# A change to a kernel

A Trainium2 kernel in Tile. Each change is traced through the code before it is run; then its result is given, and at the end why.

## The inputs

The reference program's inputs, by name, type and shape:

~~~text
L0_attn_x: float32 [2, 1024, 128]
L0_attn_Wq: float32 [128, 128]
L0_attn_Wk: float32 [128, 128]
L0_attn_Wv: float32 [128, 128]
L0_attn_Wo: float32 [128, 128]
L0_attn_W_down_kv: float32 [128, 32]
L0_attn_W_up_k: float32 [32, 128]
L0_attn_W_up_v: float32 [32, 128]
L0_ffn_router_w: float32 [160, 128]
L0_ffn_expert_bias: float32 [160]
L0_ffn_w_gate: float32 [160, 64, 128]
L0_ffn_w_down: float32 [160, 128, 64]
L0_ffn_w_gate_shared: float32 [64, 128]
L0_ffn_w_down_shared: float32 [128, 64]
L1_attn_M_init: float32 [128, 128]
L1_attn_eta_w: float32 [128]
L1_attn_eta_b: float32 [1]
L1_attn_alpha_w: float32 [128]
L1_attn_alpha_b: float32 [1]
L1_attn_gate_w: float32 [128]
L1_attn_gate_b: float32 [1]
L1_attn_vg_w1: float32 [128, 128]
L1_attn_vg_w2: float32 [128, 128]
L1_ffn_gate_w: float32 [8, 128]
L1_ffn_w13_weight: float32 [8, 512, 128]
L1_ffn_w2_weight: float32 [8, 128, 256]
~~~

## The kernel

This version passes the check below. Parts that the changes do not touch are left out, as marked.

~~~python
from contextlib import ExitStack
import concourse.bass as bass
import concourse.tile as tile
from concourse import mybir
from concourse.masks import make_identity
from concourse._compat import with_exitstack
F32 = mybir.dt.float32
I32 = mybir.dt.int32
AF = mybir.ActivationFunctionType
ALU = mybir.AluOpType
AX = mybir.AxisListType
PSUM = bass.MemoryType.PSUM
P = 128
B, S = 2, 1024
T = B * S
NT = T // P
NB = T // 512
NH, HD, DL = 16, 8, 32
NG = NH // 4
KT = S // P
CLAMP = 10000.0
DECAY = 0.01 * 0.01
SCALE = 1.0 / (128.0**0.5 + 1e-08)
NE, INTER0 = 160, 64
ROUTED_SCALE = 2.5
CH = 64
NCH = S // CH
NE1, INTER1 = 8, 256
EPS = 1e-05
LIMIT = 2000.0
def attention_general(tc, small, xnT, wq_sb, wk_sb, wv_sb, wdn_sb, wuk_sb, wuv_sb, wo_sb,
                      ident, x_sb, ln_stats):
    nc = tc.nc
    with tc.tile_pool(name="gaw", bufs=1) as aw, tc.tile_pool(name="ga2", bufs=2) as a2, \
            tc.tile_pool(name="gps_s", bufs=2, space=PSUM) as ps_s, \
            tc.tile_pool(name="gps_t", bufs=2, space=PSUM) as ps_t, \
            tc.tile_pool(name="gps_o", bufs=1, space=PSUM) as ps_o, \
            tc.tile_pool(name="gps_m", bufs=1, space=PSUM) as ps_m:
        NF = 2 * S - P
        dec = aw.tile([P, NF], F32, tag="dec", name="dec")
        nc.gpsimd.iota(dec, pattern=[[-1, NF]], base=S - P, channel_multiplier=1,
                       allow_small_or_imprecise_dtypes=True)
        nc.scalar.activation(dec, dec, AF.Abs)
        nc.scalar.activation(dec, dec, AF.Exp, scale=-DECAY)
        for b in range(B):
            qT = aw.tile([P, NG, S], F32, tag="qT", name=f"qT_{b}")
            kT = aw.tile([P, NG, S], F32, tag="kT", name=f"kT_{b}")
            vv = aw.tile([P, KT, NG * P], F32, tag="vv", name=f"vv_{b}")
            for blk in range(2):
                cols = slice(b * S + blk * 512, b * S + (blk + 1) * 512)
                own = slice(blk * 512, (blk + 1) * 512)
                for g in range(NG):
                    pq = ps_t.tile([P, 512], F32, tag="t", name="pq")
                    nc.tensor.matmul(pq, wq_sb[:, g, :], xnT[:, cols], start=True, stop=True)
                    nc.scalar.mul(qT[:, g, own], pq, SCALE)
                pkv = ps_m.tile([P, 512], F32, tag="m", name="pkv")
                nc.tensor.matmul(pkv, wk_sb, xnT[:, cols], start=True, stop=False)
                nc.tensor.matmul(pkv, wv_sb, xnT[:, cols], start=False, stop=True)
                kvT = a2.tile([P, 512], F32, tag="kvT", name="kvT")
                nc.vector.tensor_copy(kvT, pkv)
                pl = ps_m.tile([DL, 512], F32, tag="m", name="pl")
                nc.tensor.matmul(pl, wdn_sb, kvT, start=True, stop=True)
                latT = a2.tile([DL, 512], F32, tag="latT", name="latT")
                nc.vector.tensor_copy(latT, pl)
                for g in range(NG):
                    pk = ps_t.tile([P, 512], F32, tag="t", name="pk")
                    nc.tensor.matmul(pk, wuk_sb[:, g, :], latT, start=True, stop=True)
                    nc.vector.tensor_copy(kT[:, g, own], pk)
                for i in range(4):
                    pv = ps_t.tile([P, 512], F32, tag="t", name="pv")
                    nc.tensor.matmul(pv, latT[:, i * P : (i + 1) * P], wuv_sb, start=True, stop=True)
                    nc.scalar.copy(vv[:, 4 * blk + i, :], pv)
            def scores(qt, h, rs):
                g, j = divmod(h, 4)
                rows = slice(32 * j, 32 * j + 32)
                sc = ps_s.tile([P, S], F32, tag="s", name="sc")
                for kb in range(2):
# ... lines 78 to 80 left out
                e = a2.tile([P, S], F32, tag="e", name="e", bufs=3)
                nc.vector.tensor_scalar(e, sc, -CLAMP, CLAMP, ALU.max, ALU.min)
                m = small.tile([P, 1], F32, tag="m", name="m")
# ... lines 84 to 86 left out
                nm = small.tile([P, 1], F32, tag="nm", name="nm")
                nc.gpsimd.tensor_scalar(nm, m, -1.0, None, ALU.mult)
                nc.scalar.activation(e, e, AF.Exp, bias=nm, accum_out=rs[:, h : h + 1])
                return e
            def turned(e):
                et = a2.tile([P, KT, P], F32, tag="et", name="et", bufs=5)
                for c in range(2):
                    pt = ps_t.tile([P, 4, P], F32, tag="t", name="pt_e")
                    for i in range(4):
                        kt = 4 * c + i
                        nc.tensor.transpose(pt[:, i, :], e[:, kt * P : (kt + 1) * P], ident)
                    nc.scalar.copy(et[:, 4 * c : 4 * c + 4, :], pt)
                return et
            def values(g, o_ps, ets):
                for kt in range(KT):
                    for j in range(4):
                        c = (4 * g + j) * 32
                        nc.tensor.matmul(o_ps[32 * j : 32 * j + 32, g, :], vv[:, kt, c : c + 32],
                                         ets[j][:, kt, :], start=(kt == 0), stop=(kt == KT - 1))
            def projected(qt, o_ps, rs):
                t = b * KT + qt
                ri = small.tile([P, NH], F32, tag="ri", name="ri")
                nc.vector.reciprocal(ri, rs)
                rb = a2.tile([P, NH, 32], F32, tag="rb", name="rb", bufs=1)
                nc.gpsimd.tensor_copy(rb, ri.unsqueeze(2).to_broadcast([P, NH, 32]))
                pr = ps_m.tile([P, NG, P], F32, tag="m", name="pr")
                for g in range(NG):
                    nc.tensor.transpose(pr[:, g, :], rb[:, 4 * g : 4 * g + 4, :], ident)
                r_sb = a2.tile([P, NG, P], F32, tag="r_sb", name="r_sb", bufs=1)
                nc.scalar.copy(r_sb, pr)
                oT = a2.tile([P, NG, P], F32, tag="oT", name="oT")
                nc.vector.tensor_mul(oT, o_ps, r_sb)
                po = ps_m.tile([P, P], F32, tag="m", name="po")
                for g in range(NG):
                    nc.tensor.matmul(po, oT[:, g, :], wo_sb[:, g, :],
                                     start=(g == 0), stop=(g == NG - 1))
                nc.vector.tensor_add(x_sb[:, t, :], x_sb[:, t, :], po)
                ln_stats(t)
            todo = [(qt, h) for qt in range(KT) for h in range(NH)]
            state = {}
            es = {}
            for n in range(len(todo) + 1):
                if n < len(todo):
                    qt, h = todo[n]
                    if h == 0:
                        state[qt] = (ps_o.tile([P, NG, P], F32, tag="o", name="o_ps"),
                                     small.tile([P, NH], F32, tag="rs", name="rs"), [])
                    es[n] = scores(qt, h, state[qt][1])
                if n > 0:
                    qt, h = todo[n - 1]
                    o_ps, rs, ets = state[qt]
                    ets.append(turned(es.pop(n - 1)))
                    if h % 4 == 3:
                        values(h // 4, o_ps, ets[-4:])
                    if h == NH - 1:
                        projected(qt, o_ps, rs)
def attention_bounded(tc, small, xnT, wq_sb, wkc, wvc, wo_sb, ident, x_sb, ln_stats):
    nc = tc.nc
    with tc.tile_pool(name="bw", bufs=1) as bw, tc.tile_pool(name="bk", bufs=1) as bk, \
            tc.tile_pool(name="bv", bufs=2) as bv, tc.tile_pool(name="bq", bufs=4) as bq, \
            tc.tile_pool(name="be", bufs=4) as be, tc.tile_pool(name="bo", bufs=2) as bo, \
            tc.tile_pool(name="ps_a", bufs=2, space=PSUM) as ps_a, \
            tc.tile_pool(name="ps_b", bufs=3, space=PSUM) as ps_b, \
            tc.tile_pool(name="ps_v", bufs=1, space=PSUM) as ps_v, tc.manual_schedule():
        def btile(shape, name):
            return bw.tile(shape, F32, tag=name, name=name)
        oh8 = btile([P, 1], "oh8")
        nc.vector.tensor_reduce(oh8, ident[:, HD::32], AX.X, ALU.add)
        c_p = btile([P, 1], "c_p")
        nc.vector.tensor_scalar(c_p, oh8, -DECAY, DECAY, ALU.mult, ALU.add)
        c_n = btile([P, 1], "c_n")
        nc.vector.tensor_scalar(c_n, oh8, DECAY, -DECAY, ALU.mult, ALU.add)
        pos = be.tile([P, S], F32, tag="e", name="pos")
        nc.gpsimd.iota(pos, pattern=[[1, S]], base=0, channel_multiplier=0,
                       allow_small_or_imprecise_dtypes=True)
        up = btile([P, S], "up")
        nc.scalar.activation(up, pos, AF.Exp, scale=c_p)
        dn = btile([P, S], "dn")
        nc.scalar.activation(dn, pos, AF.Exp, scale=c_n)
        low = btile([P, P], "low")
        nc.gpsimd.memset(low, 1.0)
        nc.gpsimd.affine_select(low, low, [[1, P]], ALU.is_ge, 0.0, base=0, channel_multiplier=-1)
        upp = btile([P, P], "upp")
        nc.vector.tensor_scalar(upp, low, -1.0, 1.0, ALU.mult, ALU.add)
        mpad = [btile([P, 4, 4, 32], f"mpad{i}") for i in range(2)]
        for m in mpad:
            nc.gpsimd.memset(m, 0.0)
        vvs = [bv.tile([P, KT, NH, 16], F32, tag="vv", name=f"vv{b}") for b in range(B)]
        for vv in vvs:
            nc.gpsimd.memset(vv, 0.0)
            nc.gpsimd.memset(vv[:, :, :, HD : HD + 1], 1.0)
        o_ps = ps_v.tile([P, 512], F32, tag="v", name="o_ps")
        nc.vector.memset(o_ps, 0.0)
        units = [(b, qb, g) for b in range(B) for qb in range(2) for g in range(NG)]
        kl, ku = {}, {}
        ql, qu, mp, es, bs, oT, os, ris = {}, {}, {}, {}, {}, {}, {}, {}
        def pair(name):
            return ps_a.tile([P, 2, 512], F32, tag="a", name=name)
        def keys(b, g):
            kl[b, g] = bk.tile([P, S], F32, tag=f"kl{g}", name=f"kl{b}{g}")
            ku[b, g] = bk.tile([P, S], F32, tag=f"ku{g}", name=f"ku{b}{g}")
            pk = pair("pk")
            for blk in range(2):
                nc.tensor.matmul(pk[:, blk, :], wkc[:, g, :],
                                 xnT[:, b * S + blk * 512 : b * S + (blk + 1) * 512],
                                 start=True, stop=True)
            pk = pk.rearrange("p a b -> p (a b)")
            if b == 0:
                nc.vector.scalar_tensor_tensor(kl[b, g], pk, oh8, up, ALU.add, ALU.mult)
                nc.vector.scalar_tensor_tensor(ku[b, g], pk, oh8, dn, ALU.add, ALU.mult)
            else:
                raw = bq.tile([P, S], F32, tag="kraw", name="kraw", bufs=1)
                nc.scalar.activation(raw, pk, AF.Identity, bias=oh8)
                nc.gpsimd.tensor_mul(kl[b, g], raw, up)
                nc.gpsimd.tensor_mul(ku[b, g], raw, dn)
        def values(b):
            pv = pair("pv")
            for i in range(KT):
                t = b * KT + i
                nc.tensor.matmul(pv[:, i // 4, (i % 4) * P : (i % 4 + 1) * P],
                                 xnT[:, t * P : (t + 1) * P], wvc, start=True, stop=True)
            for h in range(2):
                nc.scalar.copy(vvs[b][:, 4 * h : 4 * h + 4, :, 0:HD],
                               pv[:, h, :].rearrange("p (a h d) -> p a h d", a=4, d=HD))
        def queries(u, pq):
            b, qb, g = units[u]
            own = slice(qb * 512, (qb + 1) * 512)
            nc.tensor.matmul(pq, wq_sb[:, g, :], xnT[:, b * S + qb * 512 : b * S + (qb + 1) * 512],
                             start=True, stop=True)
            ql[u] = bq.tile([P, 512], F32, tag="ql", name="ql")
            qu[u] = bq.tile([P, 512], F32, tag="qu", name="qu")
            if u < 2:
                nc.vector.scalar_tensor_tensor(ql[u], pq, SCALE, dn[:, own], ALU.mult, ALU.mult)
                nc.vector.scalar_tensor_tensor(qu[u], pq, SCALE, up[:, own], ALU.mult, ALU.mult)
            else:
                raw = bq.tile([P, 512], F32, tag="raw", name="qraw", bufs=1)
                nc.scalar.mul(raw, pq, SCALE)
                nc.gpsimd.tensor_mul(ql[u], raw, dn[:, own])
                nc.gpsimd.tensor_mul(qu[u], raw, up[:, own])
            mp[u] = bq.tile([P, 4, 4, 2], F32, tag="mp", name="mp")
        def shift(u, pm):
            pad = mpad[u % 2]
            nc.vector.tensor_reduce(pad[:, :, :, HD], mp.pop(u), AX.X, ALU.max, negate=True)
            for i in range(4):
                nc.tensor.transpose(pm[:, i * P : (i + 1) * P],
                                    pad[:, i, :, :].rearrange("p a b -> p (a b)"), ident)
            ms = bq.tile([P, 512], F32, tag="ms", name="ms", bufs=1)
            nc.scalar.copy(ms, pm)
            nc.gpsimd.tensor_add(ql[u], ql[u], ms)
            nc.gpsimd.tensor_add(qu[u], qu[u], ms)
        def largest(u, i, half):
            b, qb, g = units[u]
            qt, kb = divmod(i, 2)
            qs = slice(qt * P, (qt + 1) * P)
            lo = min(max(4 * qb + qt + 1 - 4 * kb, 0), 4) * P
            sa = pair("sa")
            todo = []
            for q, k, a, z in ((ql, kl, 0, lo), (qu, ku, lo, 512)):
                for j in range(2):
                    if a < z:
                        rows = slice(64 * half + 32 * j, 64 * half + 32 * j + 32)
                        todo.append((sa[:, j, a:z], q[u][rows, qs],
                                     k[b, g][rows, kb * 512 + a : kb * 512 + z]))
            return todo, lambda: nc.vector.tensor_reduce(
                mp[u][:, qt, 2 * half : 2 * half + 2, kb], sa, AX.X, ALU.max)
        def tile_of(u, k):
            other = 6 if units[u][1] == 0 else 2
            return None if k == other else k - (k > other)
        def exps(u, k, half):
            b, qb, g = units[u]
            kt = tile_of(u, k)
            if half == 0:
                es[u, k] = be.tile([P, 4, 512], F32, tag="e", name="e")
            e = es[u, k]
            ps = [ps_b.tile([P, 512], F32, tag="b", name="sb") for _ in range(2)]
            if kt is None:
                parts = [(ku, qu, 4 * qb + r, r * P, r * P + P) for r in range(4)]
            else:
                a = min(max(kt - 4 * qb, 0), 4) * P
                parts = [(ku, qu, kt, 0, a), (kl, ql, kt, a, 512)]
            todo = []
            for k_, q_, t, a, z in parts:
                for j in range(2):
                    if a < z:
                        rows = slice(64 * half + 32 * j, 64 * half + 32 * j + 32)
                        todo.append((ps[j][:, a:z], k_[b, g][rows, t * P : (t + 1) * P],
                                     q_[u][rows, a:z]))
            def after():
                for j in range(2):
                    nc.scalar.activation(e[:, 2 * half + j, :], ps[j], AF.Exp)
                if kt is None:
                    for j in range(2 * half, 2 * half + 2):
                        ev = e[:, j, :].rearrange("p (r c) -> p r c", c=P)
                        nc.gpsimd.tensor_mul(ev, ev, upp.unsqueeze(1).to_broadcast([P, 4, P]))
                elif half == 1 and 0 <= kt - 4 * qb < 4:
                    r = kt - 4 * qb
                    ev = e[:, :, r * P : (r + 1) * P]
                    nc.gpsimd.tensor_mul(ev, ev, low.unsqueeze(1).to_broadcast([P, 4, P]))
            return todo, after
        def both(*work):
            work = [w for w in work if w]
            for n in range(0, max((len(w[0]) for w in work), default=0), 2):
                for w in work:
                    for out, lhs, rhs in w[0][n : n + 2]:
                        nc.tensor.matmul(out, lhs, rhs, start=True, stop=True)
            for w in work:
                w[1]()
        def product(u, k, half):
            b, qb, g = units[u]
            kt = tile_of(u, k)
            e = es[u, k] if half == 0 else es.pop((u, k))
            for r in range(2 * half, 2 * half + 2) if kt is None else (None,):
                cols = slice(half * 256, half * 256 + 256) if r is None else slice(r * P, r * P + P)
                for j in range(4):
                    nc.tensor.matmul(o_ps[32 * j : 32 * j + 16, cols],
                                     vvs[b][:, kt if r is None else 4 * qb + r, 4 * g + j, :],
                                     e[:, j, cols], start=(k == 0 and half == 0), stop=(k == 8),
                                     skip_group_check=True)
            if half == 1 and k == 8:
                os[u] = bo.tile([P, 512], F32, tag="o", name="o")
                nc.scalar.copy(os[u], o_ps)
        def sums(u, pd):
            ps = pd[:, 0:16]
            for i in range(4):
                nc.tensor.matmul(ps[:, 4 * i : 4 * i + 4], os[u][:, i * P : (i + 1) * P],
                                 ident[:, HD::32], start=True, stop=True)
            ri = bo.tile([P, 16], F32, tag="ri", name="ri")
            nc.vector.reciprocal(ri, ps)
            ris[u] = bo.tile([P, 16, 32], F32, tag="rb", name="rb", bufs=1)
            nc.gpsimd.tensor_copy(ris[u], ri.unsqueeze(2).to_broadcast([P, 16, 32]))
        def divided(u, pd):
            b, qb, g = units[u]
            for i in range(4):
                nc.tensor.matmul(pd[:, i * P : (i + 1) * P],
                                 ris[u][:, 4 * i : 4 * i + 4, :].rearrange("p a b -> p (a b)"),
                                 ident, start=True, stop=True)
            oT[g] = bo.tile([P, 512], F32, tag=f"oT{g}", name=f"oT{g}", bufs=1)
            nc.vector.tensor_mul(oT[g], os[u], pd)
        def projected(u, po):
            b, qb, g = units[u]
            for i in range(4):
                for k in range(NG):
                    nc.tensor.matmul(po[:, i * P : (i + 1) * P], oT[k][:, i * P : (i + 1) * P],
                                     wo_sb[:, k, :], start=(k == 0), stop=(k == NG - 1))
            t = b * KT + 4 * qb
            nc.vector.tensor_add(x_sb[:, t : t + 4, :], x_sb[:, t : t + 4, :],
                                 po.rearrange("p (a b) -> p a b", a=4))
            for i in range(4):
                ln_stats(t + i)
        LEAD, N, U = 11, 9, len(units)
        for g in range(NG):
            keys(0, g)
        first = pair("pq01")
        for u in range(2):
            queries(u, first[:, u, :])
        end = N * U
        for s in range(-LEAD, end + 3):
            v, i = divmod(s + LEAD, N)
            u, k = divmod(s, N)
            turn = v < U and i < 8
            both(exps(*divmod(s - 1, N), 1) if 0 <= s - 1 < end else None,
                 largest(v, i, 0) if turn else None)
            if 0 <= s - 3 < end:
                product(*divmod(s - 3, N), 1)
            if i == 8 and v < U:
                one = pair("one")
                if v + 2 < U:
                    queries(v + 2, one[:, 0, :])
                if u > 0:
                    sums(u - 1, one[:, 1, :])
            both(exps(u, k, 0) if 0 <= s < end else None,
                 largest(v, i, 1) if turn else None)
            if 0 <= s - 2 < end:
                product(*divmod(s - 2, N), 0)
            if i == 8 and v < U:
                two = pair("two")
                shift(v, two[:, 0, :])
                if u > 0:
                    divided(u - 1, two[:, 1, :])
            if i == 3 and v in (0, 7):
                values(v // 7)
            if k == 4 and 5 <= u < 5 + NG:
                keys(1, u - 5)
            if i == 4 and u - 2 >= 0 and units[u - 2][2] == NG - 1:
                projected(u - 2, pair("po")[:, 0, :])
        for u in range(U - 2, U):
# ... lines 373 to 377 left out
def model(ctx, tc, x, wq, wk, wv, wo, wdown, wupk, wupv, rw, ebias, wg, wd, wgs, wds,
          m0, etaalpha, eta_b, alpha_b, gw, gate_b, vg1, vg2, gw1, w13, w2, out):
    nc = tc.nc
    const = ctx.enter_context(tc.tile_pool(name="const", bufs=1))
    def cst(shape, name):
        return const.tile(shape, F32, tag=name, name=name)
    def load(ap, shape, name):
        w = cst(shape, name)
        nc.sync.dma_start(w, ap)
        return w
    x_sb = cst([P, NT, P], "x_sb")
    xr = x.rearrange("(n p) d -> p n d", p=P)
    for i in range(4):
        nc.sync.dma_start(x_sb[:, 4 * i : 4 * i + 4, :], xr[:, 4 * i : 4 * i + 4, :])
    ident = cst([P, P], "ident")
    make_identity(nc, ident)
    ones = cst([P, P], "ones")
    nc.gpsimd.memset(ones, 1.0)
    eps_t = cst([P, 1], "eps_t")
    nc.gpsimd.memset(eps_t, EPS)
    mv = cst([P, NT, 2], "mv")
    rstd = cst([P, NT], "rstd")
    small = ctx.enter_context(tc.tile_pool(name="small", bufs=4))
    def ln_stats(t):
        st = small.tile([P, 6], F32, tag="st", name=f"st_{t}")
        nc.vector.bn_stats(st, x_sb[:, t, :])
        nc.vector.bn_aggr(mv[:, t, :], st)
    def ln_rstd():
        nc.scalar.activation(rstd, mv[:, :, 1], AF.Sqrt, bias=eps_t)
        nc.vector.reciprocal(rstd, rstd)
    def ln_block(psum, xnT, blk, xn_of):
        pt = psum.tile([P, 4, P], F32, tag="m", name="pt")
        for i in range(4):
            t = 4 * blk + i
            xn = xn_of(t)
            nc.vector.tensor_scalar(xn, x_sb[:, t, :], mv[:, t, 0:1], rstd[:, t : t + 1],
                                    ALU.subtract, ALU.mult)
            nc.tensor.transpose(pt[:, i, :], xn, ident)
        nc.scalar.copy(xnT[:, blk * 512 : (blk + 1) * 512], pt.rearrange("p a b -> p (a b)"))
    for t in range(NT):
        ln_stats(t)
    ln_rstd()
    l0w = ExitStack()
    wgp = l0w.enter_context(tc.tile_pool(name="wgp", bufs=1))
    wg_sb = wgp.tile([P, NE * INTER0], F32, tag="wg", name="wg_sb")
    with tc.tile_pool(name="aw", bufs=1) as aw:
        def aload(ap, shape, name):
            w = aw.tile(shape, F32, tag=name, name=name)
            nc.sync.dma_start(w, ap)
            return w
# ... lines 428 to 450 left out
        xnT = aw.tile([P, T], F32, tag="xnT", name="xnT")
        wkc = aw.tile([P, NG, P], F32, tag="wkc", name="wkc")
        wvc = aw.tile([P, P], F32, tag="wvc", name="wvc")
        with tc.tile_pool(name="a0", bufs=2) as a0, \
                tc.tile_pool(name="ps_0", bufs=2, space=PSUM) as ps_0:
            wkv = a0.tile([P, P], F32, tag="wkv", name="wkv")
            nc.vector.tensor_add(wkv, wk_sb, wv_sb)
            pw = ps_0.tile([P, P], F32, tag="m", name="pw")
            nc.tensor.transpose(pw, wkv, ident)
            wkvT = a0.tile([P, P], F32, tag="wkvT", name="wkvT")
            nc.vector.tensor_copy(wkvT, pw)
            pw1 = ps_0.tile([DL, P], F32, tag="m", name="pw1")
            nc.tensor.matmul(pw1, wdn_sb, wkvT, start=True, stop=True)
            w1T = a0.tile([DL, P], F32, tag="w1T", name="w1T")
            nc.vector.tensor_copy(w1T, pw1)
            pwk = ps_0.tile([P, NG * P], F32, tag="m", name="pwk")
            nc.tensor.matmul(pwk, w1T, wuk_sb.rearrange("p a b -> p (a b)"), start=True, stop=True)
            nc.vector.tensor_copy(wkc.rearrange("p a b -> p (a b)"), pwk)
            pwv = ps_0.tile([P, P], F32, tag="m", name="pwv")
            nc.tensor.matmul(pwv, w1T, wuv_sb.rearrange("p (h c) -> p h c", c=32)[:, :, 0:HD],
                             start=True, stop=True)
            nc.vector.tensor_copy(wvc, pwv)
            sqw = a0.tile([P, NG * P], F32, tag="sqw", name="sqw")
            nn = a0.tile([P, 2, NH], F32, tag="nn", name="nn")
# ... lines 475 to 479 left out
            pn = ps_0.tile([P, 2 * NH], F32, tag="m", name="pn_w")
            nc.tensor.matmul(pn, ones, nn.rearrange("p a b -> p (a b)"), start=True, stop=True)
            n1 = a0.tile([1, 2 * NH], F32, tag="n1", name="n1")
            nc.vector.tensor_copy(n1, pn[0:1, :])
            n2 = a0.tile([1, NH], F32, tag="n2", name="n2")
            nc.vector.tensor_mul(n2, n1[:, 0:NH], n1[:, NH : 2 * NH])
            nc.vector.tensor_scalar(n2, n2, (LIMIT / (SCALE * P)) ** 2, None, ALU.is_lt)
            fl = aw.tile([1, 1], I32, tag="fl", name="fl")
            nc.vector.tensor_reduce(fl, n2, AX.X, ALU.min)
            for blk in range(NB):
                ln_block(ps_0, xnT, blk, lambda t: a0.tile([P, P], F32, tag="xn", name=f"xn_{t}"))
        flag = nc.values_load(fl[0:1, 0:1], min_val=0, max_val=1,
                              skip_runtime_bounds_check_because="the result of a comparison")
        with tc.If(flag > 0) as cond:
            attention_bounded(tc, small, xnT, wq_sb, wkc, wvc, wo_sb, ident, x_sb, ln_stats)
        with cond.Else():
            attention_general(tc, small, xnT, wq_sb, wk_sb, wv_sb, wdn_sb, wuk_sb, wuv_sb, wo_sb,
                              ident, x_sb, ln_stats)
    with tc.tile_pool(name="fw", bufs=1) as fw, tc.tile_pool(name="f2", bufs=2) as f2, \
            tc.tile_pool(name="f3", bufs=3) as f3, tc.tile_pool(name="fs", bufs=3) as fs, \
            tc.tile_pool(name="f1", bufs=1) as f1, \
            tc.tile_pool(name="fd", bufs=1, space=bass.MemoryType.DRAM) as fd, \
            tc.tile_pool(name="ps_g", bufs=4, space=PSUM) as ps_g, \
            tc.tile_pool(name="ps_o", bufs=1, space=PSUM) as ps_o, \
            tc.tile_pool(name="ps_s", bufs=3, space=PSUM) as ps_s:
        def ftile(shape, name):
            return fw.tile(shape, F32, tag=name, name=name)
        def side(shape, name):
            return ps_s.tile(shape, F32, tag="s", name=name)
# ... lines 509 to 514 left out
        cD = fd.tile([NE, T], F32, tag="cD", name="cD")
        cD1 = fd.tile([NE1, T], F32, tag="cD1", name="cD1")
        def of_block(a, i):
            a = a.rearrange("p (b k) c -> p b k c", b=B)
            return a[:, :, 2 * i : 2 * i + 2, :]
        def tiles(i):
            return [b * KT + 2 * i + k for b in range(B) for k in range(2)]
        def normalized(i, xn, xnT):
            r = fs.tile([P, B, 2], F32, tag="rb", name="rb")
            nc.scalar.activation(r, of_block(mv, i)[:, :, :, 1], AF.Sqrt, bias=eps_t)
            nc.vector.reciprocal(r, r)
            yield
            pt = side([P, 4, P], "pt")
            for j, t in enumerate(tiles(i)):
                nc.vector.tensor_scalar(xn[:, j, :], x_sb[:, t, :], mv[:, t, 0:1],
                                        r[:, j // 2, j % 2 : j % 2 + 1], ALU.subtract, ALU.mult)
                nc.tensor.transpose(pt[:, j, :], xn[:, j, :], ident)
                if j == 1:
                    yield
            nc.scalar.copy(xnT, pt.rearrange("p a b -> p (a b)"))
            yield
        x0T = {}
        parts = ((0, P), (P, NE - P))
        def route0(i):
            xn = f1.tile([P, 4, P], F32, tag="xn0", name="xn0")
            x0T[i] = f2.tile([P, 512], F32, tag="x0T", name="x0T")
            yield from normalized(i, xn, x0T[i])
            pr = f1.tile([P, 4, NE], F32, tag="pr", name="pr_f")
# ... lines 543 to 553 left out
            m8 = fs.tile([P, 4, 8], F32, tag="m8", name="m8")
            sm = fs.tile([P, 4], F32, tag="sm", name="sm")
            rep = f1.tile([P, 4, NE], F32, tag="rep", name="rep")
# ... lines 557 to 561 left out
            nc.vector.tensor_reduce(sm, m8, AX.X, ALU.add)
            nc.vector.tensor_scalar(sm, sm, 1e-09, None, ALU.add)
            nc.vector.reciprocal(sm, sm)
            yield
# ... lines 566 to 569 left out
            for h, (e0, n) in enumerate(parts):
                pc = side([P, 4, P], "pc")
                for j in range(4):
                    nc.tensor.transpose(pc[:n, j, :], rep[:, j, e0 : e0 + n], ident)
                cT = f1.tile([P, 512], F32, tag=f"cT{h}", name=f"cT{h}")
                nc.scalar.copy(cT[:n], pc[:n].rearrange("p a b -> p (a b)"))
                nc.sync.dma_start(cD[e0 : e0 + n, i * 512 : (i + 1) * 512], cT[:n])
                yield
        AHEAD = 8
        NP = NE // 2
        def added(i, o_ps):
            o_sb = f1.tile([P, 512], F32, tag="o_sb", name="o_sb")
            nc.scalar.copy(o_sb, o_ps)
            pt = side([P, B, 2, P], "pt_o")
            for j in range(4):
                nc.tensor.transpose(pt[:, j // 2, j % 2, :], o_sb[:, j * P : (j + 1) * P], ident)
            xb = of_block(x_sb, i)
            nc.vector.tensor_add(xb, xb, pt)
        def experts0(i):
            o_ps = ps_o.tile([P, 512], F32, tag="o", name="of_ps")
            waiting, cs = [], {}
            def fetch(n):
                cs[n] = f3.tile([P, 512], F32, tag="cb", name="cb", bufs=AHEAD + 2)
                for s in range(2):
                    nc.sync.dma_start(cs[n][64 * s : 64 * s + 64, :],
                                      cD[2 * n + s, i * 512 : (i + 1) * 512].partition_broadcast(64))
            def down(n, hw):
                lhs = wds_sb if n == NP else wd_sb[:, n, :]
                nc.tensor.matmul(o_ps, lhs, hw, start=(n == 0), stop=(n == NP))
            for n in range(AHEAD):
                fetch(n)
            for n in range(NP + 1):
                g_ps = ps_g.tile([P, 512], F32, tag="g", name="g_ps")
                hh = f3.tile([P, 512], F32, tag="hh", name="hh")
# ... lines 604 to 607 left out
                else:
# ... lines 609 to 613 left out
                    hw = f3.tile([P, 512], F32, tag="hw", name="hw")
                    nc.vector.tensor_mul(hw, hh, cs.pop(n))
                    waiting.append((n, hw))
                if len(waiting) > 2:
                    down(*waiting.pop(0))
                yield
            while waiting:
                down(*waiting.pop(0))
            added(i, o_ps)
            for t in tiles(i):
                ln_stats(t)
        hm = ftile([P, 2], "hm")
        nc.gpsimd.memset(hm, 0.0)
        for c in range(2):
            nc.gpsimd.memset(hm[64 * c : 64 * c + 64, c : c + 1], 1.0 / CH)
        hmb = ftile([P, 2, P], "hmb")
        nc.gpsimd.tensor_copy(hmb, hm.unsqueeze(2).to_broadcast([P, 2, P]))
        gwb = ftile([P, P], "gwb")
        nc.gpsimd.tensor_copy(gwb, gw_sb.to_broadcast([P, P]))
        def memory(i):
            xn = f1.tile([P, 4, P], F32, tag="xn1", name="xn1")
            xnT = f1.tile([P, 512], F32, tag="x1T", name="x1T")
            yield from normalized(i, xn, xnT)
            ssq = fs.tile([P, 4], F32, tag="ssq", name="ssq")
            for j in range(4):
                sq = f2.tile([P, P], F32, tag="sq", name="sq")
# ... lines 640 to 644 left out
            nc.scalar.activation(ssq, ssq, AF.Sqrt)
            nc.vector.tensor_scalar(ssq, ssq, EPS, None, ALU.max)
            nc.vector.reciprocal(ssq, ssq)
            sg = fs.tile([P, 4, 2], F32, tag="sg", name="sg")
            nc.scalar.activation(sg[:, :, 0], pz[:, :, 0], AF.Sigmoid, bias=ebc)
            nc.scalar.activation(sg[:, :, 1], pz[:, :, 1], AF.Sigmoid, bias=abc)
            yield
            kw = fs.tile([P, 4, 4], F32, tag="kw", name="kw")
# ... lines 653 to 655 left out
            yield
            pk = side([P, 4, 4], "pk_m")
            for j in range(4):
                nc.tensor.matmul(pk[:, j, :], xn[:, j, :], kw[:, j, :], start=True, stop=True)
            km = fs.tile([P, 4, 2], F32, tag="km", name="km")
            nc.vector.tensor_copy(km, pk[:, :, 0:2])
            dm = fs.tile([P, 4, 2], F32, tag="dm", name="dm")
            nc.vector.tensor_sub(dm, pk[:, :, 2:4], km)
            yield
            pg = side([P, 8], "pg")
            nc.tensor.matmul(pg, gwb, km.rearrange("p a b -> p (a b)"), start=True, stop=True)
            gate = fs.tile([P, 4, 2], F32, tag="gate", name="gate")
            nc.scalar.activation(gate.rearrange("p a b -> p (a b)"), pg, AF.Sigmoid, bias=gbc)
            yield
            am = fs.tile([P, 4, 2], F32, tag="am", name="am")
            bk = fs.tile([P, 4, 2], F32, tag="bk", name="bk")
# ... lines 672 to 675 left out
            for c in range(2):
                nc.vector.tensor_scalar(bk[:, :, c], pe[:, c, :, 0], 0.2, None, ALU.mult)
                nc.vector.tensor_scalar(am[:, :, c], pe[:, c, :, 1], 0.5, -0.5, ALU.mult, ALU.add)
            yield
            nc.vector.tensor_mul(am, am, gate)
            nc.vector.tensor_scalar(am, am, 1.0, None, ALU.add)
            nc.vector.tensor_mul(bk, bk, gate)
            nc.vector.tensor_mul(bk, bk, km)
            yield
            outT = f1.tile([P, 512], F32, tag="outT", name="outT")
            siT = f1.tile([P, 512], F32, tag="siT", name="siT")
            outv = outT.rearrange("p (b n) -> p b n", b=B)
            for n in range(4):
                k, c = divmod(n, 2)
                last = i == NB - 1 and n == 3
                own = slice(n * CH, (n + 1) * CH)
                pa = side([P, B, CH], "pa")
                for b in range(B):
                    nc.tensor.matmul(pa[:, b, :], mT[b], xnT[:, b * 256 + n * CH : b * 256 + (n + 1) * CH],
                                     start=True, stop=True)
                nc.vector.tensor_copy(outv[:, :, own], pa)
                kept, dmb = [], []
                for b in range(B if not last else 0):
                    j = 2 * b + k
                    dmb.append(f2.tile([P, P], F32, tag=f"dmb{b}", name="dmb"))
                    nc.gpsimd.tensor_copy(dmb[b], dm[:, j, c : c + 1].to_broadcast([P, P]))
                    kept.append(f2.tile([P, P], F32, tag=f"kp{b}", name="kp"))
                    nc.gpsimd.tensor_scalar(kept[b], mT[b], am[:, j, c : c + 1], None, ALU.mult)
                yield
                ph = side([P, B, CH], "ph")
                nc.tensor.matmul(ph, vg1_sb, outv[:, :, own], start=True, stop=True)
                hs = fs.tile([P, B], F32, tag="hs", name="hs")
                for b in range(B):
# ... lines 709 to 715 left out
                if not last:
                    hb = f2.tile([P, B, P], F32, tag="hb", name="hb")
# ... lines 718 to 725 left out
                    ss = fs.tile([P, B], F32, tag="ss", name="ss")
                    news = []
                    for b in range(B):
                        j = 2 * b + k
                        new = f2.tile([P, P], F32, tag=f"new{b}", name="new")
                        nc.vector.scalar_tensor_tensor(new, pe[:, b, :], bk[:, j, c : c + 1], kept[b],
                                                       ALU.mult, ALU.add)
                        sq = f2.tile([P, P], F32, tag="sq", name="sq_n")
# ... lines 734 to 738 left out
                    nr = fs.tile([P, B], F32, tag="nr", name="nr")
# ... lines 740 to 763 left out
        def top2(s, n, name):
            gt = f1.tile([P, 4, n, n], F32, tag=name + "gt", name=name + "gt")
            eq = f1.tile([P, 4, n, n], F32, tag=name + "eq", name=name + "eq")
            rank = fs.tile([P, 4, n], F32, tag=name, name=name)
# ... lines 768 to 780 left out
        def route1(i):
            xn = f1.tile([P, 4, P], F32, tag="xn0", name="xn2")
            x2T[i] = f2.tile([P, 512], F32, tag="x2T", name="x2T")
# ... lines 784 to 788 left out
            mx = fs.tile([P, 4], F32, tag="mx", name="mx")
            nc.vector.tensor_reduce(mx, pl, AX.X, ALU.max)
            pr = fs.tile([P, 4, NE1], F32, tag="pr1", name="pr_g")
# ... lines 792 to 797 left out
            gmax = fs.tile([P, 4, 4], F32, tag="gmax", name="gmax")
# ... lines 799 to 813 left out
            cT = f1.tile([NE1, 512], F32, tag="cT2", name="cT2")
# ... lines 815 to 818 left out
        def experts1(i):
            o_ps = ps_o.tile([P, 512], F32, tag="o", name="og_ps")
            waiting = []
            cs = []
            for e in range(NE1):
                cs.append(f3.tile([P, 512], F32, tag="cb", name="cb1", bufs=AHEAD + 2))
                nc.sync.dma_start(cs[e], cD1[e, i * 512 : (i + 1) * 512].partition_broadcast(P))
            def down(k, hw):
                nc.tensor.matmul(o_ps, w2_sb[:, k, :], hw, start=(k == 0), stop=(k == 2 * NE1 - 1))
            for k in range(2 * NE1):
                e, half = divmod(k, 2)
                at = e * 2 * INTER1 + half * P
                g_ps = ps_g.tile([P, 512], F32, tag="g", name="gg_ps")
                nc.tensor.matmul(g_ps, w13_sb[:, at : at + P], x2T[i], start=True, stop=True)
                u_ps = ps_g.tile([P, 512], F32, tag="g", name="u_ps")
                nc.tensor.matmul(u_ps, w13_sb[:, at + INTER1 : at + INTER1 + P], x2T[i],
                                 start=True, stop=True)
                hh = f3.tile([P, 512], F32, tag="hh", name="hh_g")
                nc.scalar.activation(hh, g_ps, AF.Silu)
                nc.vector.tensor_mul(hh, hh, u_ps)
                hw = f3.tile([P, 512], F32, tag="hw", name="hw_g")
                nc.vector.tensor_mul(hw, hh, cs[e])
                waiting.append((k, hw))
                if len(waiting) > 1:
                    down(*waiting.pop(0))
                yield
            while waiting:
                down(*waiting.pop(0))
            added(i, o_ps)
            for b in range(B):
# ... lines 849 to 851 left out
        def stage():
            while beside:
                try:
                    next(beside[0])
                    return
                except StopIteration:
                    beside.pop(0)
        def run(main, n=1):
            for _ in main:
                for _ in range(n):
                    stage()
        def finish():
            while beside:
                stage()
# ... lines 866 to 892 left out
    def heads(w):
        n = w.shape[0]
        padded = np.zeros((n, NH, 32), w.dtype)
        padded[:, :, :HD] = w.reshape(n, NH, HD)
        return padded.reshape(n, NG, P)
# ... lines 898 to 925 left out
def kernel(**inputs):
# ... lines 927 to 931 left out
    for name, a in _laid_out(np, {k: np.asarray(v) for k, v in inputs.items()}).items():
        a = np.ascontiguousarray(a)
        arrays[f"in_{name}"] = a
        args.append(nc.dram_tensor(f"in_{name}", a.shape, mybir.dt.from_np(a.dtype),
                                   kind="ExternalInput").ap())
    args.append(nc.dram_tensor("out_x", (T, P), F32, kind="ExternalOutput").ap())
# ... lines 938 to 942 left out
~~~

## The check

Each version is built for the chip and then run in the instruction-level simulator with its race detector on. The run must end, and the outputs must be finite and agree with the reference within bounds. A version can fail by a data race, a semaphore race, a deadlock, NaN or inf, wrong values, a read of memory that it has not written, or a refusal by the build. The simulator fills memory that was never written with NaN and refuses most reads of bytes that still belong to an earlier tile. Tile gives a tile its slot at its first write; tiles of one tag take their slots in the order in which the code first writes them, while other ready work may be reordered; a deadlock over slots is found when the kernel is built. The race detector takes semaphore waits and drains, with what follows from them, as order. Queue order serves between TensorE's matmuls and transposes, except in the row-tile case below; on another engine it does not order a compute instruction's write after an earlier compute instruction's read, whatever the distance. It also counts as data races, when nothing orders them, two engines on one PSUM bank and 32-partition quadrant, reads included; two matmuls from different row tiles of one tiling mode into one bank and quadrant; and two Pool instructions in which different Q7 cores both read or both write the same 16 partitions, the cores being counted from each operand's start partition. A wait on an engine's compute instruction covers its earlier compute instructions. Most reads of SBUF or PSUM bytes last written under another tensor's name are refused, padding included.

## Change 1, to the kernel above

~~~diff
--- before.py
+++ after.py
@@ -146,8 +146,7 @@
             tc.tile_pool(name="bv", bufs=2) as bv, tc.tile_pool(name="bq", bufs=4) as bq, \
             tc.tile_pool(name="be", bufs=4) as be, tc.tile_pool(name="bo", bufs=2) as bo, \
             tc.tile_pool(name="ps_a", bufs=2, space=PSUM) as ps_a, \
-            tc.tile_pool(name="ps_b", bufs=3, space=PSUM) as ps_b, \
-            tc.tile_pool(name="ps_v", bufs=1, space=PSUM) as ps_v, tc.manual_schedule():
+            tc.tile_pool(name="ps_b", bufs=4, space=PSUM) as ps_b, tc.manual_schedule():
         def btile(shape, name):
             return bw.tile(shape, F32, tag=name, name=name)
         oh8 = btile([P, 1], "oh8")
@@ -171,12 +170,10 @@
         mpad = [btile([P, 4, 4, 32], f"mpad{i}") for i in range(2)]
         for m in mpad:
             nc.gpsimd.memset(m, 0.0)
-        vvs = [bv.tile([P, KT, NH, 16], F32, tag="vv", name=f"vv{b}") for b in range(B)]
+        vvs = [bv.tile([P, KT, NH + 1, 16], F32, tag="vv", name=f"vv{b}") for b in range(B)]
         for vv in vvs:
             nc.gpsimd.memset(vv, 0.0)
             nc.gpsimd.memset(vv[:, :, :, HD : HD + 1], 1.0)
-        o_ps = ps_v.tile([P, 512], F32, tag="v", name="o_ps")
-        nc.vector.memset(o_ps, 0.0)
         units = [(b, qb, g) for b in range(B) for qb in range(2) for g in range(NG)]
         kl, ku = {}, {}
         ql, qu, mp, es, bs, oT, os, ris = {}, {}, {}, {}, {}, {}, {}, {}
@@ -195,10 +192,12 @@
                 nc.vector.scalar_tensor_tensor(kl[b, g], pk, oh8, up, ALU.add, ALU.mult)
                 nc.vector.scalar_tensor_tensor(ku[b, g], pk, oh8, dn, ALU.add, ALU.mult)
             else:
-                raw = bq.tile([P, S], F32, tag="kraw", name="kraw", bufs=1)
-                nc.scalar.activation(raw, pk, AF.Identity, bias=oh8)
-                nc.gpsimd.tensor_mul(kl[b, g], raw, up)
-                nc.gpsimd.tensor_mul(ku[b, g], raw, dn)
+                for blk in range(2):
+                    own = slice(blk * 512, (blk + 1) * 512)
+                    raw = bq.tile([P, 512], F32, tag="raw", name="kraw", bufs=2)
+                    nc.scalar.activation(raw, pk[:, own], AF.Identity, bias=oh8)
+                    nc.gpsimd.tensor_mul(kl[b, g][:, own], raw, up[:, own])
+                    nc.gpsimd.tensor_mul(ku[b, g][:, own], raw, dn[:, own])
         def values(b):
             pv = pair("pv")
             for i in range(KT):
@@ -206,7 +205,7 @@
                 nc.tensor.matmul(pv[:, i // 4, (i % 4) * P : (i % 4 + 1) * P],
                                  xnT[:, t * P : (t + 1) * P], wvc, start=True, stop=True)
             for h in range(2):
-                nc.scalar.copy(vvs[b][:, 4 * h : 4 * h + 4, :, 0:HD],
+                nc.scalar.copy(vvs[b][:, 4 * h : 4 * h + 4, 0:NH, 0:HD],
                                pv[:, h, :].rearrange("p (a h d) -> p a h d", a=4, d=HD))
         def queries(u, pq):
             b, qb, g = units[u]
@@ -219,7 +218,7 @@
                 nc.vector.scalar_tensor_tensor(ql[u], pq, SCALE, dn[:, own], ALU.mult, ALU.mult)
                 nc.vector.scalar_tensor_tensor(qu[u], pq, SCALE, up[:, own], ALU.mult, ALU.mult)
             else:
-                raw = bq.tile([P, 512], F32, tag="raw", name="qraw", bufs=1)
+                raw = bq.tile([P, 512], F32, tag="raw", name="qraw", bufs=2)
                 nc.scalar.mul(raw, pq, SCALE)
                 nc.gpsimd.tensor_mul(ql[u], raw, dn[:, own])
                 nc.gpsimd.tensor_mul(qu[u], raw, up[:, own])
@@ -291,20 +290,28 @@
                         nc.tensor.matmul(out, lhs, rhs, start=True, stop=True)
             for w in work:
                 w[1]()
-        def product(u, k, half):
+        def product(u, k):
             b, qb, g = units[u]
             kt = tile_of(u, k)
-            e = es[u, k] if half == 0 else es.pop((u, k))
-            for r in range(2 * half, 2 * half + 2) if kt is None else (None,):
-                cols = slice(half * 256, half * 256 + 256) if r is None else slice(r * P, r * P + P)
+            e = es.pop((u, k))
+            o_ps = ps_b.tile([P, 512], F32, tag="b", name="o_ps")
+            for r in range(4) if kt is None else (None,):
+                cols = slice(0, 512) if r is None else slice(r * P, r * P + P)
                 for j in range(4):
-                    nc.tensor.matmul(o_ps[32 * j : 32 * j + 16, cols],
-                                     vvs[b][:, kt if r is None else 4 * qb + r, 4 * g + j, :],
-                                     e[:, j, cols], start=(k == 0 and half == 0), stop=(k == 8),
-                                     skip_group_check=True)
-            if half == 1 and k == 8:
+                    h = 4 * g + j
+                    nc.tensor.matmul(o_ps[32 * j : 32 * j + 32, cols],
+                                     vvs[b][:, kt if r is None else 4 * qb + r, h : h + 2, :]
+                                     .rearrange("p a b -> p (a b)"),
+                                     e[:, j, cols], start=True, stop=True)
+            if k == 0:
                 os[u] = bo.tile([P, 512], F32, tag="o", name="o")
-                nc.scalar.copy(os[u], o_ps)
+                nc.vector.tensor_copy(os[u], o_ps)
+            elif k % 2 == 0:
+                nc.vector.tensor_add(os[u], os[u], o_ps)
+            else:
+                part = bo.tile([P, 512], F32, tag="part", name="part", bufs=1)
+                nc.scalar.copy(part, o_ps)
+                nc.gpsimd.tensor_add(os[u], os[u], part)
         def sums(u, pd):
             ps = pd[:, 0:16]
             for i in range(4):
@@ -317,9 +324,9 @@
         def divided(u, pd):
             b, qb, g = units[u]
             for i in range(4):
-                nc.tensor.matmul(pd[:, i * P : (i + 1) * P],
-                                 ris[u][:, 4 * i : 4 * i + 4, :].rearrange("p a b -> p (a b)"),
-                                 ident, start=True, stop=True)
+                nc.tensor.transpose(pd[:, i * P : (i + 1) * P],
+                                    ris[u][:, 4 * i : 4 * i + 4, :].rearrange("p a b -> p (a b)"),
+                                    ident)
             oT[g] = bo.tile([P, 512], F32, tag=f"oT{g}", name=f"oT{g}", bufs=1)
             nc.vector.tensor_mul(oT[g], os[u], pd)
         def projected(u, po):
@@ -340,14 +347,14 @@
         for u in range(2):
             queries(u, first[:, u, :])
         end = N * U
-        for s in range(-LEAD, end + 3):
+        for s in range(-LEAD, end + 4):
             v, i = divmod(s + LEAD, N)
             u, k = divmod(s, N)
             turn = v < U and i < 8
             both(exps(*divmod(s - 1, N), 1) if 0 <= s - 1 < end else None,
                  largest(v, i, 0) if turn else None)
             if 0 <= s - 3 < end:
-                product(*divmod(s - 3, N), 1)
+                product(*divmod(s - 3, N))
             if i == 8 and v < U:
                 one = pair("one")
                 if v + 2 < U:
@@ -356,8 +363,6 @@
                     sums(u - 1, one[:, 1, :])
             both(exps(u, k, 0) if 0 <= s < end else None,
                  largest(v, i, 1) if turn else None)
-            if 0 <= s - 2 < end:
-                product(*divmod(s - 2, N), 0)
             if i == 8 and v < U:
                 two = pair("two")
                 shift(v, two[:, 0, :])
~~~

### Trace

1. The hunks, in order.
- Pools: `ps_v` goes, and `ps_b` (tag "b") rises from 3 to 4 slots.
- `vvs` gains a 17th head slot. The long-lived `o_ps` and its memset go.
- `keys`, b=1: `raw` is split into two [P,512] halves and moves to tag "raw", bufs=2.
- `values`: the copy writes heads `0:NH` only.
- `queries`: `qraw` gets bufs=2.
- `product`: one call per (u,k), a fresh `o_ps` from tag "b", 32 output rows per head, and accumulation into SBUF `os[u]` on VectorE, ScalarE and GpSimd, with a new tag "part".
- `divided`: matmul against `ident` becomes `transpose`.
- Loop: end+4 instead of end+3, `product` at s-3 only, and the half-0 call goes.

2. PSUM: `ps_a` is 2 x 2 banks and `ps_b` is 4 x 1 bank, 8 in all, as before (4+3+1). SBUF change per partition: `vv` +2 x 8 x 16 x 4 = +1024 B, kraw -4096, "raw" +2048, "part" +2048, net +1024 B. The total cannot be formed, since the `aw` loads are left out.

3. Are the new lhsT bytes written? `h : h + 2` reaches index 16 at h=15, inside NH+1=17. `memset(vv, 0.0)` covers the whole tile, and the second memset sets column 8 of all 17 slots to 1. The slice is 32 contiguous floats. Output partitions 32j..32j+31 are column tiles at 0/32/64/96, with K=128, so no row tiles are involved. Each `o_ps` is written on all 128 partitions and 512 columns: in one pass for a normal kt, in four column blocks for `kt is None`. With `start=True` on each matmul, the Trainium skill ("PSUM — Partial Sum Buffer") says bits are cleared and data kept, so earlier blocks survive. `os[u]` reads only written bytes.

4. Values. Rows 32j+16..31 of `os` now hold head h+1's values weighted by head h's exponentials, which are finite. `sums` picks rows 8, 40, 72, 104 through `ident[:, HD::32]`, still head h's ones column. In `projected`, those extra rows meet `wo_sb`. Row 32j+8 was already nonzero (sum/sum = 1) in the passing code, so `wo_sb` is zero-padded there, and `heads` shows zero padding for rows 8..31. The use of it on `wo` lies in left-out lines. The transpose of a [128,128] fp32 operand gives in.T, equal to the old `lhsT.T @ ident`.

5. Engines. `tensor_add(os[u], os[u], o_ps)` has one PSUM input on VectorE. ScalarE copies PSUM to `part`, and GpSimd adds two SBUF tiles starting at partition 0. Each `o_ps` has one reader engine. In `keys`, b=1, ScalarE alone reads `pk`, one bank per half. All are legal.

6. Timing of the final sum. `product(u,8)` runs at s = 9u+11. `sums(u-1)` runs at i==8, meaning s+11 ≡ 8, so k=6 and s = 9u+6, after product(u-1,8) at 9u+2. The extra step s=147 (end=144) has s-3=144, not below end, and v=17, i=5, u=16, k=3, so it emits nothing. The tail lines 373 to 377 are left out.

7. Tag "b" slots, 4. Per step the writes are: exps half 1 takes 2 tiles, `product` takes 1, exps half 0 takes 2. The readers (`activation`, or the evacuation) are written right after each group. These tiles free without waiting on later PE work unless the reader needs another slot: `e` for the activation, `part` or `os[u]` for the evacuation. `part` (one slot) frees after the GpSimd add written beside it.

8. Tag "e", 4 slots. e(s) is first written in step s, second `both`. It is now freed by `product` at step s+3, written before the second `both` of that step. At the write of e(s), e(s-1) and e(s-2) are live and e(s-3) was just consumed, so 3 or 4 slots suffice. `pos` was freed by `up`/`dn`.

9. Tag "o", `bo` has bufs=2. The first write of `os[u]` moves from k==8 to k==0:
`if k == 0: os[u] = bo.tile(... tag="o")`, `nc.vector.tensor_copy(os[u], o_ps)`.
That is step s = 9u+3, where before it was 9u+11. The last reader of `os[u]` is `nc.vector.tensor_mul(oT[g], os[u], pd)` in `divided(u)`, called at step 9(u+1)+6 = 9u+15. `os[u+2]` is written at 9u+21, after that. With u=0: os0 lives over steps 3..15, os1 over 12..24, os2 from 21. Two slots fit while `divided` is called in the loop.

10. Does the loop call it for every unit? The guard is `i == 8 and v < U`. At s = 9u+6, v = (9u+17)//9 = u+1. v<16 needs u ≤ 14, so `sums(u-1)` and `divided(u-1)` run in the loop up to unit 13, at s=132. Units 14 and 15 go to the tail `for u in range(U - 2, U)`. os13 is written at 120 and freed at 132. os14 is written at 129 (13 and 14 live). os15 is written at 138, with os13 already freed. Both stay live until the tail, which makes exactly two slots.

11. Does `divided` itself wait on anything later? `oT[g]` has one slot per g, freed by `projected`. `projected(u-2)` runs at i==4, so k=2: for unit 3, u=5, s=47. divided(3) ran at 9·4+6=42, and divided(4) rewrites oT0 at 51, after 47. For unit 11 it is s=119, and divided(12) is at 123. This order is unchanged and closes.

12. Tag "raw", 2 slots, shared by kraw and qraw with equal shape and bufs. `keys(1,g)` runs at k==4, s=9u+4 for u=5..8. Each raw is freed by the two GpSimd muls after it, which need the `kl{g}` slot of batch 0 (bufs=1). kl[0,0] is last read by unit 4: exps(4,8) half 1 at s=45, before keys at 49. kl[0,3] is last read by unit 7 at 72, before keys(1,3) at 76. The second half writes an already allotted tile. `largest(v=8)` begins at s=61, after keys(1,0) at 49. No cycle forms.

13. Row tiles in bank reuse. A "b" slot passes between row-tiled score matmuls and the full-row product only through a release, which follows a ScalarE or VectorE read that waited on the earlier matmul. That wait chain orders the two writes. The removed memset carried only an order for the old `o_ps`. Under the old layout the four j matmuls also went to separate quadrants.

14. Cross-engine updates of `os[u]`: VectorE copy at k=0, GpSimd add at odd k, VectorE add at even k. They are RAW and WAW on one tile, and Tile emits those waits. The GpSimd operands all start at partition 0, so each core keeps its own 16 partitions.

15. Weighing. No slot cycle, unwritten read or illegal operand appears in the printed lines. The riskiest new access is the read of `vvs[b][..., h : h + 2, :]` at h=15, closed by `NH + 1` and `nc.gpsimd.memset(vv, 0.0)`. Next come the earlier `os[u]` slot, closed in steps 9 and 10, and the junk rows, which rest on the zero padding in `heads`. The 1 KiB growth is not summed. The forecast is a pass.

Verdict before the run: it passes the check (chance of passing: 77 in 100).

### Result

The version passed the check.

## Why change 1 passed

A near version read memory that it had not written, or went out of bounds:

~~~text
RuntimeError: Attempt to read data for psum tensor o_ps_592 (id: 57) accessed memory that's potentially conflicting with
  - sb_565 (line 258, id: 51)
~~~

From that version to this one:

~~~diff
--- before.py
+++ after.py
@@ -171,5 +171,5 @@
         for m in mpad:
             nc.gpsimd.memset(m, 0.0)
-        vvs = [bv.tile([P, KT, NH, 16], F32, tag="vv", name=f"vv{b}") for b in range(B)]
+        vvs = [bv.tile([P, KT, NH + 1, 16], F32, tag="vv", name=f"vv{b}") for b in range(B)]
         for vv in vvs:
             nc.gpsimd.memset(vv, 0.0)
@@ -193,8 +193,10 @@
                 nc.vector.scalar_tensor_tensor(ku[b, g], pk, oh8, dn, ALU.add, ALU.mult)
             else:
-                raw = bq.tile([P, S], F32, tag="kraw", name="kraw", bufs=1)
-                nc.scalar.activation(raw, pk, AF.Identity, bias=oh8)
-                nc.gpsimd.tensor_mul(kl[b, g], raw, up)
-                nc.gpsimd.tensor_mul(ku[b, g], raw, dn)
+                for blk in range(2):
+                    own = slice(blk * 512, (blk + 1) * 512)
+                    raw = bq.tile([P, 512], F32, tag="raw", name="kraw", bufs=2)
+                    nc.scalar.activation(raw, pk[:, own], AF.Identity, bias=oh8)
+                    nc.gpsimd.tensor_mul(kl[b, g][:, own], raw, up[:, own])
+                    nc.gpsimd.tensor_mul(ku[b, g][:, own], raw, dn[:, own])
         def values(b):
             pv = pair("pv")
@@ -204,5 +206,5 @@
                                  xnT[:, t * P : (t + 1) * P], wvc, start=True, stop=True)
             for h in range(2):
-                nc.scalar.copy(vvs[b][:, 4 * h : 4 * h + 4, :, 0:HD],
+                nc.scalar.copy(vvs[b][:, 4 * h : 4 * h + 4, 0:NH, 0:HD],
                                pv[:, h, :].rearrange("p (a h d) -> p a h d", a=4, d=HD))
         def queries(u, pq):
@@ -217,5 +219,5 @@
                 nc.vector.scalar_tensor_tensor(qu[u], pq, SCALE, up[:, own], ALU.mult, ALU.mult)
             else:
-                raw = bq.tile([P, 512], F32, tag="raw", name="qraw", bufs=1)
+                raw = bq.tile([P, 512], F32, tag="raw", name="qraw", bufs=2)
                 nc.scalar.mul(raw, pq, SCALE)
                 nc.gpsimd.tensor_mul(ql[u], raw, dn[:, own])
@@ -297,6 +299,8 @@
                 cols = slice(0, 512) if r is None else slice(r * P, r * P + P)
                 for j in range(4):
-                    nc.tensor.matmul(o_ps[32 * j : 32 * j + 16, cols],
-                                     vvs[b][:, kt if r is None else 4 * qb + r, 4 * g + j, :],
+                    h = 4 * g + j
+                    nc.tensor.matmul(o_ps[32 * j : 32 * j + 32, cols],
+                                     vvs[b][:, kt if r is None else 4 * qb + r, h : h + 2, :]
+                                     .rearrange("p a b -> p (a b)"),
                                      e[:, j, cols], start=True, stop=True)
             if k == 0:
~~~

The place most easily broken is the evacuation of `o_ps`. It now comes from the rotating tag "b", shared with `sb`, and is read whole by `nc.vector.tensor_copy(os[u], o_ps)`, `tensor_add` or `nc.scalar.copy(part, o_ps)`. The deciding rule is the check's: most reads of SBUF or PSUM bytes last written under another tensor's name are refused.

The near version wrote `o_ps[32 * j : 32 * j + 16, cols]`, 4 x 16 = 64 of 128 partitions. Partitions 32j+16..32j+31 still held an earlier score tile, hence the message's pair `o_ps_592` and `sb_565`. The reading instruction is not named; it is likely the `tensor_copy` at `k == 0`. The same 16-row matmul stands in the original kernel, protected by `nc.vector.memset(o_ps, 0.0)` on a tile with its own pool `ps_v`.

This version writes `o_ps[32 * j : 32 * j + 32, cols]`, all 128 partitions, from `h : h + 2`. At h=15 that reaches slot 16, which `NH + 1` provides and `nc.gpsimd.memset(vv, 0.0)` writes; the copy in `values` is narrowed to `0:NH`. The Trainium skill ("PSUM — Partial Sum Buffer") says a first matmul clears bits and keeps data, so the four column blocks of the `kt is None` case survive. On the chip: not run.

The trace in hindsight. Step 3 decided it: every `o_ps` is written over 128 partitions and 512 columns before the whole-tile read.

Step 13 is false in "The removed memset carried only an order for the old `o_ps`". It also wrote the 64 partitions that the 16-row matmuls skipped and `nc.scalar.copy(os[u], o_ps)` read. The near version's refusal shows this.

Step 4 rested on left-out lines for the zero padding of `wo_sb`, steps 6 and 10 on the left-out tail, step 2 on the unformed SBUF total. The pass settles all three for the simulator: the extra rows do no harm within bounds, two "o" slots suffice, and the added 1024 B fit.

To carry over. When a PSUM tile moves from its own memset buffer to a rotating tag and is still read whole, count the partitions and columns that the matmuls write under the new tile's name. If the output is widened to cover them, check that the widened lhsT slice is allocated and written at the last index.
